# A change to a kernel

A Trainium2 kernel in raw Bass. Each change is traced through the code before it is run; then its result is given, and at the end why.

## The inputs

From the reference program:

~~~python
kernel_name = 'mk_seq_preln_d1_jaxref_r8_88c9b0'
~~~

The reference program's inputs, by name, type and shape:

~~~text
L0_attn_x: float32 [2, 512, 256]
L0_attn_W_qkv: float32 [6144, 256]
L0_attn_conv_w: float32 [6144, 4]
L0_attn_W_ab: float32 [32, 256]
L0_attn_b_ab: float32 [32]
L0_attn_W_g: float32 [2048, 256]
L0_attn_W_o: float32 [256, 2048]
L0_ffn_Wr: float32 [256, 12]
L0_ffn_br: float32 [12]
L0_ffn_w1: float32 [12, 256, 640]
L0_ffn_b1: float32 [12, 640]
L0_ffn_w2: float32 [12, 640, 256]
L0_ffn_b2: float32 [12, 256]
L0_ffn_Wp1: float32 [256, 128]
L0_ffn_bp1: float32 [128]
L0_ffn_Wp2: float32 [128, 1]
L0_ffn_bp2: float32 [1]
~~~

## The kernel

This version passes the check below. Parts that the changes do not touch are left out, as marked.

~~~python
from contextlib import ExitStack
import numpy as np
import concourse.bass as bass
# ... lines 4 to 9 stand in the diff
P = 128
B, SEQ, D = 2, 512, 256
TOK = B * SEQ
NT = TOK // P
NC = SEQ // P
KD = D // P
HEADS = 16
TAPS = 4
HG = 2
GROUPS = HEADS // HG
M = HG * NT
BLK = 32
NB = P // BLK
E, TOPK, I = 12, 3, 640
KI = I // P
LN_EPS = 1e-5
NORM_EPS2 = 1e-24
STREAMS = HG * B
# ... lines 28 to 33 left out
def block_kernel(nc, x, wqkvg, convw, wab, bab, wo, wr, br, w1, b1, w2, b2, wp1, bp1, wp2, bp2, out):
    with ExitStack() as ctx:
        def sb(name, shape, dt=F32):
            return ctx.enter_context(nc.sbuf_tensor(name, shape, dt))
        def sem(name):
            return ctx.enter_context(nc.semaphore(name))
        bank = [ctx.enter_context(nc.psum_tensor(f"bank{i}", [P, 512], F32)) for i in range(8)]
        decay_dram = nc.dram_tensor("decay_rows", [HEADS, TOK], F32).ap()
        chunk_decay_dram = nc.dram_tensor("chunk_decay_rows", [HEADS, NT], F32).ap()
        lower_dram = nc.dram_tensor("lower_blocks", [NB, M, BLK, BLK], F32).ap()
        invT_dram = nc.dram_tensor("inverse_blocks_t", [NB, M, BLK, BLK], F32).ap()
        inv_dram = nc.dram_tensor("inverse_blocks", [NB, M, BLK, BLK], F32).ap()
        resid = sb("resid", [P, NT, D])
        normedT = sb("normedT", [P, KD, TOK])
        ident = sb("ident", [P, P])
        ones = sb("ones", [P, P])
        stats = sb("stats", [P, NT, 6])
# ... lines 51 to 130 stand in the diff
            step(s)
# ... lines 132 to 138 stand in the diff
                                            ALU.subtract, ALU.mult)
            return s
        def wait_alone(eng, what, value):
            value = eng.to_reg(value)
            eng.wait_ge(consts, 9)
            eng.wait_ge(what, value)
        w_in = [sem("w_in_head0"), sem("w_in_head1")]
        decay_in = [sem("decay_in_b0"), sem("decay_in_b1")]
# ... lines 147 to 163 left out
        inverted = sem("inverted")
        inverse_t = sem("inverse_t")
        inv_out, inv_in = sem("inv_out"), sem("inv_in")
        merge_mm = sem("merge_mm")
        merge_v, merge_s = sem("merge_v"), sem("merge_s")
        ks_done, rhs_done, y_done, y_copied = sem("ks_done"), sem("rhs_done"), sem("y_done"), sem("y_copied")
        gain_done, inner_done, inner_scaled = sem("gain_done"), sem("inner_done"), sem("inner_scaled")
        o_done, state_done = sem("o_done"), sem("state_done")
# ... lines 172 to 181 stand in the diff
        ab_ready, ab_z, ab_exp, ab_sig = sem("ab_ready"), sem("ab_z"), sem("ab_exp"), sem("ab_sig")
        rows_ready, rows_sb, decay_cols, chunk_in = sem("rows_ready"), sem("rows_sb"), sem("decay_cols"), sem("chunk_in")
        dram_rows, decay_sb = sem("dram_rows"), sem("decay_sb")
        step1 = sem("step1")
        with nc.Block() as block:
            @block.sync
            def _(sp):
                sp.dma_start(resid[:, :, :], x.rearrange("(n p) d -> p n d", p=P)).then_inc(in_x, 16)
                sp.dma_start(wab_sb[:, :, :], wab).then_inc(in_small, 16)
                sp.dma_start(bab_sb[:, :], bab.partition_broadcast(P)).then_inc(in_small, 16)
# ... lines 192 to 195 left out
                sp.dma_start(chunk_decay[:, :, :], chunk_decay_dram.partition_broadcast(P)).then_inc(chunk_in, 16)
                sp.wait_ge(chunk_in, 16)
            @block.gpsimd
            def _(pool):
# ... lines 200 to 202 left out
                nc.gpsimd.memset(half[:, :], 0.5).then_inc(consts, 1)
                nc.gpsimd.memset(conv_far[:, :, :], 0.0).then_inc(consts, 1)
                nc.gpsimd.memset(invT[:, :, :], 0.0).then_inc(consts, 1)
                nc.gpsimd.memset(inv_low[:, :, :], 0.0).then_inc(consts, 1)
# ... lines 207 to 212 left out
            @block.vector
            def _(dve):
                count = [0]
                def step(ins):
                    count[0] += 1
                    ins.then_inc(step1, 1)
                    dve.wait_ge(step1, count[0])
# ... lines 220 to 226 stand in the diff
                dve.wait_ge(ab_ready, 1)
                dve.wait_ge(in_small, 32)
                nc.vector.tensor_tensor(alpha_beta[:, :, :], bank[4][:, 0:NT * 32].rearrange("p (n h) -> p n h", n=NT),
                                        bab_sb[:, :].unsqueeze(1).to_broadcast([P, NT, 32]), ALU.add).then_inc(ab_z, 1)
                dve.wait_ge(ab_exp, 1)
                step(nc.vector.tensor_scalar(alpha_beta[:, :, :], alpha_beta[:, :, :], 1.0, None, ALU.add))
                nc.vector.reciprocal(alpha_beta[:, :, :], alpha_beta[:, :, :]).then_inc(ab_sig, 1)
                dve.wait_ge(rows_ready, 1)
                for k in range(2):
                    s = nc.vector.tensor_copy(alpha_rows[:, k * 512:(k + 1) * 512], bank[5 + k][0:HEADS, :])
# ... lines 237 to 244 left out
                nc.vector.tensor_tensor_scan(decay_rows, reset_rows, impulse_rows, 0.0, ALU.mult, ALU.add).then_inc(rows_sb, 1)
# ... lines 246 to 253 left out
            def _(act):
                act.wait_ge(consts, 9)
                act.wait_ge(var_ready, 1)
                nc.scalar.activation(rstd[:, :].unsqueeze(2), mean_var[:, :, 1:2], ACT.Sqrt, bias=eps_col[:, :]).then_inc(std_ready, 1)
                act.wait_ge(ab_z, 1)
                nc.scalar.activation(alpha_beta[:, :, :], alpha_beta[:, :, :], ACT.Exp, scale=-1.0).then_inc(ab_exp, 1)
            @block.tensor
            def _(pe):
                pe.wait_ge(consts, 9)
                pe.wait_ge(normed_ready, 1)
                for k in range(KD):
                    for n in range(NT):
                        b_no = 2 * k + n // 4
# ... lines 267 to 290 left out
        def until(eng, what, per, g, k, alone=False):
            if isinstance(g, int) and g * per + k <= 0:
                return
            (wait_alone if alone else type(eng).wait_ge)(eng, what, g * per + (k + 1))
        def tokens(b, c=None):
            return slice(b * SEQ, (b + 1) * SEQ) if c is None else slice(b * SEQ + c * P, b * SEQ + (c + 1) * P)
# ... lines 297 to 302 left out
        with nc.Block() as block:
            @block.sync
            def _(sp):
                def load_w(g, hh):
                    sp.dma_start(w_sb[:, hh, :, :, :], wqkvg[bass.ds(g * HG + hh, 1)].squeeze(0)).then_inc(w_in[hh], 16)
                    sp.dma_start(cw_sb[:, hh, :, :], convw[bass.ds(g * HG + hh, 1)].squeeze(0)).then_inc(w_in[hh], 16)
# ... lines 309 to 311 left out
                def during_front(g, last, sub_g, back_g):
# ... lines 313 to 328 left out
                    sp.wait_ge(blocks_out, g * (16 * NB) + 16 * NB)
# ... lines 330 to 344 left out
                def load_wo(g, par):
                    until(sp, wo_added, 4, g, 0)
                    sp.dma_start(wo_sb[:, par, :, :], wo[bass.ds(g * HG, HG)].rearrange("h e d -> e h d")).then_inc(wo_in, 16)
# ... lines 348 to 365 left out
            def _(pe):
# ... lines 367 to 458 left out
                def back(g, par):
# ... lines 460 to 464 left out
                    for i in range(SLOTS + 3):
# ... lines 466 to 471 left out
                        if 1 <= i <= SLOTS:
# ... lines 473 to 484 left out
                            nc.tensor.matmul(bank[j % 3][:, 0:P], invT[:, m, :], rhs, start=True, stop=True).then_inc(y_done, 1)
# ... lines 486 to 510 left out
                    for n in range(NT):
# ... lines 512 to 514 left out
                        if n % 2:
                            s.then_inc(wo_done, 1)
# ... lines 517 to 530 left out
            def _(act):
                def turn_inverse(g):
                    until(act, inverted, 1, g, 1)
                    nc.scalar.copy(sub_in, sub_inv.rearrange("p a b -> p b a")).then_inc(inverse_t, 1)
                def front(g, par, sub_g):
                    def outer_taps(u):
# ... lines 537 to 545 left out
                        nc.scalar.activation(conv[:, u % 2, :], bank[typ][:, :], ACT.Copy,
                                             scale=cw_sb[:, hh, typ, 3:4]).then_inc(far_done, 1)
                        until(act, near_done, 3 * PAIRS, g, max(u - 1, 0))
                        nc.scalar.activation(conv_far[:, u % 2, 3:512], bank[typ][:, 0:509], ACT.Copy,
                                             scale=cw_sb[:, hh, typ, 0:1]).then_inc(far_done, 1)
                    def silu(u):
# ... lines 552 to 556 left out
                        dst = (qT[:, par, hh, tokens(b)], kT[:, par, hh, tokens(b)], vT[:, p % 2, :])[typ]
                        nc.scalar.activation(dst, conv[:, u % 2, :], ACT.Silu).then_inc(silu_done, 1)
                        if typ == 2:
                            until(act, proj_done, 4 * PAIRS, g, 4 * p + 4)
                            nc.scalar.activation(gated[:, par, hh, tokens(b)], bank[3][:, :], ACT.Silu).then_inc(silu_done, 1)
# ... lines 562 to 578 left out
                def merge(g):
                    until(act, merge_mm, 8, g, 2)
                    nc.scalar.mul(cross[96:128, :, 0:32], blocks_of(bank[2][96:128, :], 32), -1.0).then_inc(merge_s, 1)
                    until(act, merge_mm, 8, g, 3)
                    nc.scalar.copy(inv64[32:64, :, 0:32], blocks_of(bank[6][32:64, :], 32)).then_inc(merge_s, 1)
                    until(act, merge_mm, 8, g, 6)
                    nc.scalar.mul(cross[64:128, 8:16, :], blocks_of(bank[5][64:128, :], 64), -1.0).then_inc(merge_s, 1)
                    until(act, merge_mm, 8, g, 8)
                    nc.scalar.copy(invT[0:64, 8:16, 64:128], blocks_of(bank[0][0:64, :], 64)).then_inc(merge_s, 1)
                def back(g, par):
                    def inner(i):
# ... lines 590 to 592 left out
                        nc.scalar.activation(o_sb[:, i % 2, :], bank[3 + i % 2][:, 0:P], ACT.Copy,
                                             scale=qk_scales[:, par, hh, b * NC + c, 1:2]).then_inc(inner_scaled, 1)
                    for i in range(SLOTS + 1):
                        if i < SLOTS:
                            until(act, y_done, SLOTS, g, i + 1)
                            until(act, inner_done, SLOTS, g, max(i - 1, 0))
                            nc.scalar.copy(y_sb[:, i % 2, :], bank[i % 3][:, 0:P]).then_inc(y_copied, 1)
# ... lines 600 to 615 left out
            def _(pool):
                def front(g, par):
                    def add_outer(u):
                        until(pool, far_done, 6 * PAIRS, g, 2 * u + 2)
                        nc.gpsimd.tensor_tensor(conv[:, u % 2, :], conv[:, u % 2, :], conv_far[:, u % 2, :],
                                                ALU.add).then_inc(near_done, 1)
                    def square(p):
                        hh, b = divmod(p, B)
                        for qk, src in enumerate((qT, kT)):
# ... lines 625 to 627 left out
                            nc.gpsimd.tensor_tensor(squares[:, qk, :], s, s, ALU.mult).then_inc(squared, 1)
                    def roots(p):
                        until(pool, sums_read, PAIRS, g, p + 1)
                        until(pool, post_v, PAIRS, g, p)
                        nc.gpsimd.tensor_tensor(norms[:, 1, :], norms[:, 0, :], half[:, :], ALU.pow).then_inc(rooted, 1)
                    def impulse(p):
# ... lines 634 to 636 left out
                        nc.gpsimd.tensor_tensor(decayed[:, :, :], ident[:, :].unsqueeze(1).to_broadcast([P, NC, P]),
                                                qk_scales[:, par, hh, b * NC:(b + 1) * NC, 3:4].to_broadcast([P, NC, P]),
                                                ALU.mult).then_inc(impulses, 1)
# ... lines 640 to 655 left out
                    nc.gpsimd.memset(sub_inv.rearrange("p a b -> p (a b)")[:, 0:BLK * BLK:BLK + 1], 1.0).then_inc(cleared, 1)
# ... lines 657 to 662 left out
            def _(dve):
                def substitute(g, k):
                    s, part = divmod(k, 2)
# ... lines 666 to 678 left out
                    ins.then_inc(*((sub_step, 1) if k < SUB_STEPS - 1 else (inverted, 1)))
                def front(g, par, sub_g):
                    count = [0]
                    def step(ins):
                        count[0] += 1
                        ins.then_inc(front_step, 1)
                        until(dve, front_step, FRONT_STEPS, g, count[0])
                    def inner_taps(u):
# ... lines 687 to 692 left out
                        nc.vector.scalar_tensor_tensor(conv[:, u % 2, 2:512], bank[typ][:, 0:510],
                                                       cw_sb[:, hh, typ, 1:2], conv[:, u % 2, 2:512],
                                                       ALU.mult, ALU.add).then_inc(conv_done, 1)
                    def scales(p):
# ... lines 697 to 699 left out
                        nc.vector.tensor_scalar(norms[:, 0, :], bank[4][:, 0:8], NORM_EPS2, None, ALU.max).then_inc(sums_read, 1)
                        until(dve, sums_read, PAIRS, g, p + 1)
                        step(nc.vector.reciprocal(sc[:, :, 3:4], norms[:, 0, NC:2 * NC].unsqueeze(2)))
                        nc.vector.tensor_tensor(sc[:, :, 3:4], sc[:, :, 3:4],
                                                alpha_beta[:, b * NC:(b + 1) * NC, bass.ds(g * HG + (HEADS + hh), 1)],
                                                ALU.mult).then_inc(scaled, 1)
# ... lines 706 to 712 left out
                    def chunk_mats(p):
                        hh, b = divmod(p, B)
                        until(dve, impulses, PAIRS, g, p + 1)
                        dve.wait_ge(decay_in[b], g * (16 * HG) + 16 * (hh + 1))
                        step(nc.vector.tensor_tensor_scan(decayed[:, :, :].rearrange("p c t -> p (c t)"), decay_bc[:, b, :],
                                                          decayed[:, :, :].rearrange("p c t -> p (c t)"), 0.0, ALU.mult, ALU.add))
                        for c2 in range(2):
                            until(dve, products, 2 * PAIRS, g, 2 * p + c2 + 1)
                            m = hh * NT + b * NC + 2 * c2
                            nc.vector.tensor_tensor(masks[:, par, m:m + 2, :, :],
                                                    bank[6 + c2][:, :].rearrange("p (c a t) -> p c a t", c=2, a=2),
                                                    decayed[:, 2 * c2:2 * c2 + 2, :].unsqueeze(2).to_broadcast([P, 2, 2, P]),
                                                    ALU.mult).then_inc(post_m, 1)
                        until(dve, turned_k, PAIRS, g, p + 1)
                        nc.vector.tensor_tensor(vk[:, par, 1, hh, b * NC:(b + 1) * NC, :],
                                                bank[4][:, :].rearrange("p (c e) -> p c e", c=NC),
                                                decayed[:, :, P - 1:P].to_broadcast([P, NC, P]), ALU.mult).then_inc(post_k, 1)
# ... lines 730 to 751 left out
                def merge(g):
                    until(dve, merge_mm, 8, g, 1)
                    nc.vector.tensor_scalar(cross[32:64, :, 0:32], blocks_of(bank[0][32:64, :], 32), -1.0, None, ALU.mult).then_inc(merge_v, 1)
                    until(dve, merge_mm, 8, g, 3)
                    nc.vector.tensor_copy(invT[0:32, :, 32:64], blocks_of(bank[4][0:32, :], 32)).then_inc(merge_v, 1)
                    until(dve, merge_mm, 8, g, 4)
                    nc.vector.tensor_copy(invT[64:96, :, 96:128], blocks_of(bank[1][64:96, :], 32)).then_inc(merge_v, 1)
                    until(dve, merge_mm, 8, g, 5)
                    nc.vector.tensor_scalar(cross[64:128, 0:8, :], blocks_of(bank[3][64:128, :], 64), -1.0, None, ALU.mult).then_inc(merge_v, 1)
                    until(dve, merge_mm, 8, g, 7)
                    nc.vector.tensor_copy(invT[0:64, 0:8, 64:128], blocks_of(bank[7][0:64, :], 64)).then_inc(merge_v, 1)
                def back(g, par, sub_g):
                    def right_side(i):
# ... lines 765 to 768 left out
                        nc.vector.scalar_tensor_tensor(rhs_sb[:, i % 2, :], bank[i % 3][:, 0:P],
                                                       neg_decay[:, n, bass.ds(g * HG + hh, 1)], vk[:, par, 0, hh, n, :],
                                                       ALU.mult, ALU.add).then_inc(rhs_done, 1)
                    def gain(i):
                        c, s_no, hh, b, m = slot(i)
                        until(dve, gain_done, KS_SLOTS, g, i + 1)
                        if c == 0:
                            nc.vector.tensor_copy(state[:, s_no, :], bank[5][:, 0:P]).then_inc(state_done, 1)
                        else:
                            nc.vector.scalar_tensor_tensor(state[:, s_no, :], state[:, s_no, :],
                                                           chunk_decay[:, bass.ds(g * HG + hh, 1), b * NC + c], bank[5][:, 0:P],
                                                           ALU.mult, ALU.add).then_inc(state_done, 1)
                    def outputs(i):
                        c, s_no, hh, b, m = slot(i)
                        until(dve, inner_scaled, SLOTS, g, i + 1)
                        nc.vector.scalar_tensor_tensor(o_sb[:, i % 2, :], bank[3 + i % 2][:, P:2 * P],
                                                       qk_scales[:, par, hh, b * NC + c, 2:3], o_sb[:, i % 2, :],
                                                       ALU.mult, ALU.add).then_inc(o_done, 1)
                    def gate(c):
                        until(dve, o_turned, SLOTS, g, 4 * c + 4)
                        v = gated[:, par, :, :].rearrange("p h (b t) -> p h b t", b=B)[:, :, :, c * P:(c + 1) * P]
                        nc.vector.tensor_tensor(v, v, bank[6 + c % 2][:, :].rearrange("p (h b t) -> p h b t", h=HG, b=B),
                                                ALU.mult).then_inc(o_gated, 1)
# ... lines 792 to 803 left out
                    for q in range(4):
# ... lines 805 to 808 left out
                        nc.vector.tensor_tensor(resid[:, 2 * q:2 * q + 2, :], resid[:, 2 * q:2 * q + 2, :],
                                                bank[q][:, :].rearrange("p (n d) -> p n d", n=2), ALU.add).then_inc(wo_added, 1)
# ... lines 811 to 813 left out
                with dve.Fori(0, GROUPS // 2 - 1) as it:
                    for half_no in range(2):
                        g = it * 2 + half_no
                        front(g + 1, 1 - half_no, g)
                        merge(g)
                        back(g, half_no, g + 1)
                front(LAST, 1, LAST - 1)
                merge(LAST - 1)
                back(LAST - 1, 0, LAST)
                for k in range(SUB_STEPS - SUB_FRONT, SUB_STEPS):
# ... lines 824 to 884 stand in the diff
                pe.wait_ge(turned_sb3, 4)
                pe.wait_ge(e_small, 128)
                for n in range(NT):
                    for k in range(KD):
# ... lines 889 to 894 stand in the diff
                for n in range(NT):
                    s = nc.tensor.transpose(bank[6 + n // 4][0:E, (n % 4) * P:(n % 4 + 1) * P], token_w[:, n, :], ident[:, :])
# ... lines 897 to 925 stand in the diff
                            s = nc.tensor.matmul(bank[0][:, k * B + b:k * B + b + 1], acc[:, b * NC + c, k * P:(k + 1) * P], ones[:, 0:1],
                                                 start=c == 0, stop=c == NC - 1)
                s.then_inc(pool_mm, 1)
                pe.wait_ge(pool_sb, 1)
                for k in range(KD):
                    s = nc.tensor.matmul(bank[1][:, 0:B], wp1_sb[:, k, :], pooled[:, k * B:(k + 1) * B], start=k == 0, stop=k == KD - 1)
                s.then_inc(hid_mm, 1)
                pe.wait_ge(hid_sb, 1)
                nc.tensor.matmul(bank[2][:, 0:B], wp2_bc, hidden, start=True, stop=True).then_inc(phi_mm, 1)
# ... lines 935 to 950 stand in the diff
                step(nc.vector.tensor_tensor(logits, bank[4][:, 0:NT * E].rearrange("p (n e) -> p n e", n=NT),
                                             br_sb.unsqueeze(1).to_broadcast([P, NT, E]), ALU.add))
                step(nc.vector.tensor_reduce(row_max, logits, AX.X, ALU.max))
                nc.vector.tensor_tensor(logits, logits, row_max.unsqueeze(2).to_broadcast([P, NT, E]), ALU.subtract).then_inc(shifted, 1)
                dve.wait_ge(exped, 1)
                step(nc.vector.tensor_reduce(row_sum, probs, AX.X, ALU.add))
                step(nc.vector.reciprocal(row_inv, row_sum))
                step(nc.vector.tensor_tensor(probs, probs, row_inv.unsqueeze(2).to_broadcast([P, NT, E]), ALU.mult))
                for n in range(NT):
                    s = nc.vector.max(top8[:, n, :], probs[:, n, :])
                step(s)
                for n in range(NT):
                    s = nc.vector.max_index(top_idx[:, n, :], top8[:, n, :], probs[:, n, :])
                step(s)
                nc.vector.tensor_copy(top_no, top_idx[:, :, :])
                nc.vector.tensor_tensor(top_w, top8[:, :, 0:TOPK], top8[:, :, 0:1].to_broadcast([P, NT, TOPK]), ALU.subtract).then_inc(top_shift, 1)
                dve.wait_ge(top_exp, 1)
                step(nc.vector.tensor_reduce(top_sum, top_w, AX.X, ALU.add))
                step(nc.vector.reciprocal(top_sum, top_sum))
                step(nc.vector.tensor_tensor(top_w, top_w, top_sum.unsqueeze(2).to_broadcast([P, NT, TOPK]), ALU.mult))
                dve.wait_ge(expert_no_ready, 1)
                for k in range(TOPK):
                    one = pick_one if k else picked[:, :, 0:E]
                    step(nc.vector.tensor_tensor(one, expert_no.unsqueeze(1).to_broadcast([P, NT, E]),
                                                 top_no[:, :, k:k + 1].to_broadcast([P, NT, E]), ALU.is_equal))
                    if k:
                        step(nc.vector.tensor_tensor(picked[:, :, 0:E], picked[:, :, 0:E], pick_one, ALU.add))
                        step(nc.vector.tensor_tensor(pick_one, pick_one, top_w[:, :, k:k + 1].to_broadcast([P, NT, E]), ALU.mult))
                        step(nc.vector.tensor_tensor(picked[:, :, E:2 * E], picked[:, :, E:2 * E], pick_one, ALU.add))
# ... lines 980 to 985 stand in the diff
                step(nc.vector.tensor_tensor(expert_w[:, E:2 * E], bank[5][:, E:2 * E], expert_w[:, 0:E], ALU.mult))
                nc.vector.tensor_tensor(token_w, picked[:, :, 0:E], expert_w[:, E:2 * E].unsqueeze(1).to_broadcast([P, NT, E]),
                                        ALU.mult).then_inc(weights_ready, 1)
                dve.wait_ge(wT_ready, 1)
                for k in range(2):
                    s = nc.vector.tensor_copy(token_wT[0:E, k * 512:(k + 1) * 512], bank[6 + k][0:E, :])
# ... lines 992 to 1008 stand in the diff
                nc.vector.tensor_scalar(hidden, bank[1][:, 0:B], bp1_sb, 0.0, ALU.add, ALU.max).then_inc(hid_sb, 1)
                dve.wait_ge(phi_mm, 1)
                nc.vector.tensor_scalar(phi, bank[2][:, 0:B], bp2_sb, None, ALU.add).then_inc(phi_z, 1)
                dve.wait_ge(phi_exp, 1)
                step(nc.vector.tensor_scalar(phi, phi, 1.0, None, ALU.add))
                step(nc.vector.reciprocal(phi, phi))
                step(nc.vector.tensor_scalar(phi, phi, 0.7, -0.8, ALU.is_gt, ALU.mult))
                step(nc.vector.tensor_scalar(phi, phi, 1.0, None, ALU.add))
                for n in range(NT):
                    nc.vector.scalar_tensor_tensor(resid[:, n, :], acc[:, n, :], phi[:, n // NC:n // NC + 1], resid[:, n, :],
                                                   ALU.mult, ALU.add).then_inc(final, 1)
# ... lines 1020 to 1056 left out
~~~

## The check

Each version is built for the chip and then run in the instruction-level simulator with its race detector on. The run must end, and the outputs must be finite and agree with the reference within bounds. A version can fail by a data race, a semaphore race, a deadlock, NaN or inf, wrong values, a read of memory that it has not written, or a refusal by the build. The simulator fills memory that was never written with NaN and refuses most reads of bytes that still belong to an earlier tile.

## Change 1, to the kernel above

~~~diff
--- before.py
+++ after.py
@@ -4,6 +4,7 @@
 from concourse import mybir
 F32 = mybir.dt.float32
 U32 = mybir.dt.uint32
+F32R = mybir.dt.float32r
 ALU = mybir.AluOpType
 ACT = mybir.ActivationFunctionType
 AX = mybir.AxisListType
@@ -51,80 +52,53 @@
         mean_var = sb("mean_var", [P, NT, 2])
         rstd = sb("rstd", [P, NT])
         eps_col = sb("eps_col", [P, 1])
-        wab_sb = sb("wab_sb", [P, KD, 2 * HEADS])
-        bab_sb = sb("bab_sb", [P, 2 * HEADS])
-        alpha_beta = sb("alpha_beta", [P, NT, 2 * HEADS])
-        decay_from_start = sb("decay_from_start", [P, NT, HEADS])
-        neg_decay = sb("neg_decay", [P, NT, HEADS])
-        chunk_decay = sb("chunk_decay", [P, HEADS, NT])
-        qT = sb("qT", [P, 2, HG, TOK])
-        kT = sb("kT", [P, 2, HG, TOK])
-        gated = sb("gated", [P, 2, HG, TOK])
-        vk = sb("vk", [P, 2, 2, HG, NT, P])
-        masks = sb("masks", [P, 2, M, 2, P])
-        invT = sb("invT", [P, M, P])
-        inv_low = sb("inv_low", [P, M, 64])
+        attention_memory = ctx.enter_context(ExitStack())
+        def att_sb(name, shape, dt=F32):
+            return attention_memory.enter_context(nc.sbuf_tensor(name, shape, dt))
+        wab_sb = att_sb("wab_sb", [P, KD, 2 * HEADS])
+        bab_sb = att_sb("bab_sb", [P, 2 * HEADS])
+        alpha_beta = att_sb("alpha_beta", [P, NT, 2 * HEADS])
+        decay_from_start = att_sb("decay_from_start", [P, NT, HEADS])
+        neg_decay = att_sb("neg_decay", [P, NT, HEADS])
+        chunk_decay = att_sb("chunk_decay", [P, HEADS, NT])
+        qT = att_sb("qT", [P, 2, HG, TOK])
+        kT = att_sb("kT", [P, 2, HG, TOK])
+        gated = att_sb("gated", [P, 2, HG, TOK])
+        vk = att_sb("vk", [P, 2, 2, HG, NT, P])
+        masks = att_sb("masks", [P, 2, M, 2, P])
+        invT = att_sb("invT", [P, M, P])
+        inv_low = att_sb("inv_low", [P, M, 64])
         inv64 = inv_low[0:64, :, :]
         inv32 = inv_low[64:96, :, 0:BLK]
-        state = sb("state", [P, STREAMS, P])
-        qk_scales = sb("qk_scales", [P, 2, HG, NT, 4])
-        w_sb = sb("w_sb", [P, 2, KD, 4, P])
-        cw_sb = sb("cw_sb", [P, 2, 3, TAPS])
-        decay_bc = sb("decay_bc", [P, B, SEQ])
-        wo_sb = sb("wo_sb", [P, 2, HG, D])
-        conv = sb("conv", [P, 2, 512])
-        conv_far = sb("conv_far", [P, 2, 512])
-        vT = sb("vT", [P, 2, 512])
-        squares = sb("squares", [P, 2, 512])
-        decayed = sb("decayed", [P, NC, P])
-        norms = sb("norms", [P, 2, 8])
-        half = sb("half", [P, 8])
-        rhs_sb = sb("rhs_sb", [P, 2, P])
-        y_sb = sb("y_sb", [P, 2, P])
-        o_sb = sb("o_sb", [P, 2, P])
-        blocks = sb("blocks", [NB * M, 2, BLK, BLK])
+        state = att_sb("state", [P, STREAMS, P])
+        qk_scales = att_sb("qk_scales", [P, 2, HG, NT, 4])
+        w_sb = att_sb("w_sb", [P, 2, KD, 4, P])
+        cw_sb = att_sb("cw_sb", [P, 2, 3, TAPS])
+        decay_bc = att_sb("decay_bc", [P, B, SEQ])
+        wo_sb = att_sb("wo_sb", [P, 2, HG, D])
+        conv = att_sb("conv", [P, 2, 512])
+        conv_far = att_sb("conv_far", [P, 2, 512])
+        vT = att_sb("vT", [P, 2, 512])
+        squares = att_sb("squares", [P, 2, 512])
+        decayed = att_sb("decayed", [P, NC, P])
+        norms = att_sb("norms", [P, 2, 8])
+        half = att_sb("half", [P, 8])
+        rhs_sb = att_sb("rhs_sb", [P, 2, P])
+        y_sb = att_sb("y_sb", [P, 2, P])
+        o_sb = att_sb("o_sb", [P, 2, P])
+        blocks = att_sb("blocks", [NB * M, 2, BLK, BLK])
         sub_in, sub_inv = blocks[:, 0, :, :], blocks[:, 1, :, :]
-        cross = sb("cross", [P, M, 64])
-        sub_tmp = sb("sub_tmp", [P, 256])
+        cross = att_sb("cross", [P, M, 64])
+        sub_tmp = att_sb("sub_tmp", [P, 256])
         qT_flat = qT[:, :, :, :].rearrange("p s a b -> p (s a b)")
         kT_flat = kT[:, :, :, :].rearrange("p s a b -> p (s a b)")
         alpha_rows, reset_rows, impulse_rows, decay_rows = (qT_flat[0:HEADS, k * TOK:(k + 1) * TOK] for k in range(4))
         chunk_end_rows = kT_flat[0:HEADS, 0:NT]
-        w1_sb = [v[:, 0:KD * I].rearrange("p (k i) -> p k i", k=KD) for v in (qT_flat, kT_flat)]
-        w2_sb = [v[:, KD * I:KD * I + KI * D].rearrange("p (k d) -> p k d", k=KI) for v in (qT_flat, kT_flat)]
-        hT = [masks[:, :, :, :, :].rearrange("p s m a t -> p (s m a t)")[:, 0:KI * TOK].rearrange("p (k t) -> p k t", k=KI),
-              vk[:, :, :, :, :, :].rearrange("p s a h n t -> p (s a h n t)")[:, 0:KI * TOK].rearrange("p (k t) -> p k t", k=KI)]
-        gated_flat = gated[:, :, :, :].rearrange("p s h t -> p (s h t)")
-        acc = gated_flat[:, 0:NT * D].rearrange("p (n d) -> p n d", n=NT)
-        normed = gated_flat[:, NT * D:2 * NT * D].rearrange("p (n d) -> p n d", n=NT)
-        small = vk[:, :, :, :, :, :].rearrange("p s a h n t -> p (s a h n t)")[:, KI * TOK:]
-        def carve():
-            at = [0]
-            def take(*shape):
-                n = int(np.prod(shape))
-                v = small[:, at[0]:at[0] + n]
-                at[0] += n
-                if len(shape) == 2:
-                    v = v.rearrange("p (a b) -> p a b", a=shape[0])
-                return v
-            return take
-        take = carve()
-        wr_sb, br_sb = take(KD, E), take(E)
-        b1_sb, b2_sb = take(E, KI), take(D)
-        wp1_sb, bp1_sb, wp2_sb, bp2_sb = take(KD, P), take(1), take(1), take(1)
-        wp2_bc = take(P)
-        expert_no = take(E)
-        logits, probs = take(NT, E), take(NT, E)
-        row_max, row_sum, row_inv = take(NT), take(NT), take(NT)
-        top8, top_no, top_w = take(NT, 8), take(NT, 8), take(NT, TOPK)
-        top_sum = take(NT)
-        picked = take(NT, 2 * E)
-        pick_one = take(NT, E)
-        pick_sum, expert_w = take(2 * E), take(2 * E)
-        token_w = take(NT, E)
-        token_wT = take(TOK)
-        pooled, hidden, phi = take(2 * KD), take(B), take(B)
-        top_idx = ctx.enter_context(nc.sbuf_tensor("top_idx", [P, NT, 8], U32))
+        normed = gated[:, :, :, :].rearrange("p s h t -> p (s h t)")[:, 0:NT * D].rearrange("p (n d) -> p n d", n=NT)
+        def matmul_parts(out, lhs, rhs, first, last):
+            for i, (a, b) in enumerate(((0, 0), (0, 1), (1, 0))):
+                s = nc.tensor.matmul(out, lhs[a], rhs[b], start=first and i == 0, stop=last and i == 2)
+            return s
         def layernorm(dve, step):
             for n in range(NT):
                 s = nc.vector.bn_stats(stats[:, n, :], resid[:, n, :])
@@ -132,7 +106,7 @@
             for n in range(NT):
                 s = nc.vector.bn_aggr(mean_var[:, n, :], stats[:, n, :])
             return s
-        def apply_norm(dve, step):
+        def apply_norm(dve, step, normed):
             step(nc.vector.reciprocal(rstd[:, :], rstd[:, :]))
             for n in range(NT):
                 s = nc.vector.tensor_scalar(normed[:, n, :], resid[:, n, :], mean_var[:, n, 0:1], rstd[:, n:n + 1],
@@ -172,10 +146,13 @@
         o_turned, o_gated = sem("o_turned"), sem("o_gated")
         wo_done, wo_added = sem("wo_done"), sem("wo_added")
         front_step, sub_step = sem("front_step"), sem("sub_step")
+        h_mm, y_mm, y_acc = sem("h_mm"), sem("y_mm"), sem("y_acc")
+        w_high, w_split = sem("w_high"), sem("w_split")
+        h_relu, h_split = sem("h_relu"), sem("h_split")
         by_group = (proj_done, far_done, near_done, conv_done, silu_done, squared, sums_done, sums_read, rooted, scaled, impulses,
                     turned_v, turned_k, products, post_v, post_k, post_m, cleared, inverted, inverse_t, merge_mm, merge_v, merge_s,
                     ks_done, rhs_done, y_done, y_copied, gain_done, inner_done, inner_scaled, o_done, state_done, o_turned, o_gated,
-                    wo_done, wo_added, front_step, sub_step)
+                    wo_done, wo_added, front_step, sub_step, h_mm, h_relu, h_split, y_mm, y_acc, w_high, w_split)
         in_x, in_small = sem("in_x"), sem("in_small")
         consts, var_ready, std_ready, normed_ready = sem("consts"), sem("var_ready"), sem("std_ready"), sem("normed_ready")
         turned, turned_sb = sem("turned"), sem("turned_sb")
@@ -220,7 +197,7 @@
                 dve.wait_ge(in_x, 16)
                 layernorm(dve, step).then_inc(var_ready, 1)
                 dve.wait_ge(std_ready, 1)
-                apply_norm(dve, step).then_inc(normed_ready, 1)
+                apply_norm(dve, step, normed).then_inc(normed_ready, 1)
                 for k in range(4):
                     dve.wait_ge(turned, k + 1)
                     nc.vector.tensor_copy(normedT[:, k // 2, (k % 2) * 512:(k % 2 + 1) * 512], bank[k][:, :]).then_inc(turned_sb, 1)
@@ -824,61 +801,144 @@
                     substitute(LAST, k)
                 merge(LAST)
                 back(LAST, 1, None)
-        e_small, e_w = sem("e_small"), [sem("e_w_even"), sem("e_w_odd")]
+        attention_memory.close()
+        def moe_sb(name, shape, dt=F32):
+            return sb(name, shape, dt)[tuple(slice(None) for _ in shape)]
+        acc = moe_sb("acc", [P, NT, D])
+        normed_x = moe_sb("normed_x", [P, NT, D])
+        w1_raw, w2_raw = ([moe_sb(f"{w}_raw{par}", shape) for par in range(2)] for w, shape in (("w1", [P, KD, I]), ("w2", [P, KI, D])))
+        w1_sb, w2_sb = ([[moe_sb(f"{w}_{part}{par}", shape, F32R) for part in ("high", "low")] for par in range(2)]
+                        for w, shape in (("w1", [P, KD, I]), ("w2", [P, KI, D])))
+        hT = [[moe_sb(f"hT_{part}{par}", [P, KI, SEQ], F32R) for part in ("high", "low")] for par in range(2)]
+        h_raw = moe_sb("h_raw", [P, 4, SEQ])
+        x_parts = [moe_sb(f"x_{part}", [P, KD, TOK], F32R) for part in ("high", "low")]
+        wr_sb, br_sb = moe_sb("wr_sb", [P, KD, E]), moe_sb("br_sb", [P, E])
+        b1_sb, b2_sb = moe_sb("b1_sb", [P, E, KI]), moe_sb("b2_sb", [P, D])
+        wp1_sb, bp1_sb, wp2_sb, bp2_sb = moe_sb("wp1_sb", [P, KD, P]), moe_sb("bp1_sb", [P, 1]), moe_sb("wp2_sb", [P, 1]), moe_sb("bp2_sb", [P, 1])
+        wp2_bc = moe_sb("wp2_bc", [P, P])
+        expert_no = moe_sb("expert_no", [P, E])
+        logits, probs = moe_sb("logits", [P, NT, E]), moe_sb("probs", [P, NT, E])
+        row_max, row_sum, row_inv = moe_sb("row_max", [P, NT]), moe_sb("row_sum", [P, NT]), moe_sb("row_inv", [P, NT])
+        top8, top_no, top_w = moe_sb("top8", [P, NT, 8]), moe_sb("top_no", [P, NT, 8]), moe_sb("top_w", [P, NT, TOPK])
+        top_idx = moe_sb("top_idx", [P, NT, 8], U32)
+        top_sum = moe_sb("top_sum", [P, NT])
+        picked = moe_sb("picked", [P, NT, 2 * E])
+        pick_one = moe_sb("pick_one", [P, NT, E])
+        pick_sum, expert_w = moe_sb("pick_sum", [P, 2 * E]), moe_sb("expert_w", [P, 2 * E])
+        token_w = moe_sb("token_w", [P, NT, E])
+        token_wT = moe_sb("token_wT", [P, TOK])
+        pooled, hidden, phi = moe_sb("pooled", [P, 2 * KD]), moe_sb("hidden", [P, B]), moe_sb("phi", [P, B])
+        e_small = sem("e_small")
+        w1_in, w2_in = [sem("w1_in_even"), sem("w1_in_odd")], [sem("w2_in_even"), sem("w2_in_odd")]
         var3, std3, normed3, turned3, turned_sb3 = sem("var3"), sem("std3"), sem("normed3"), sem("turned3"), sem("turned_sb3")
         logits_ready, shifted, exped, top_shift, top_exp = sem("logits_ready"), sem("shifted"), sem("exped"), sem("top_shift"), sem("top_exp")
         picks, pick_sums, weights_ready, wT_ready, wT_sb = sem("picks"), sem("pick_sums"), sem("weights_ready"), sem("wT_ready"), sem("wT_sb")
         bias_mm, bias_sb = sem("bias_mm"), sem("bias_sb")
         expert_no_ready = sem("expert_no_ready")
-        h_mm, h_sb, y_mm, y_acc = sem("h_mm"), sem("h_sb"), sem("y_mm"), sem("y_acc")
+        x_high, x_split = sem("x_high"), sem("x_split")
         pool_mm, pool_sb, hid_mm, hid_sb, phi_mm, phi_z, phi_exp = (sem("pool_mm"), sem("pool_sb"), sem("hid_mm"), sem("hid_sb"),
                                                                     sem("phi_mm"), sem("phi_z"), sem("phi_exp"))
         final, stored = sem("final"), sem("stored")
         step3 = sem("step3")
-        H_PER, Y_PER = 2 * KI, NT
+        UNITS, PAIR_UNITS = 2 * E, 4
+        H_PER, Y_PER = KI, NC
+        LAST_PAIR = E // 2 - 1
         with nc.Block() as block:
             @block.sync
             def _(sp):
+                def load_expert(pair, par):
+                    e = pair * 2 + par
+                    until(sp, w_split, 2, e - 1, -1)
+                    sp.dma_start(w1_raw[par], w1[bass.ds(e, 1)].squeeze(0).rearrange("(k p) i -> p k i", p=P)).then_inc(w1_in[par], 16)
+                    until(sp, w_split, 2, e - 1, 0)
+                    sp.dma_start(w2_raw[par], w2[bass.ds(e, 1)].squeeze(0).rearrange("(k p) d -> p k d", p=P)).then_inc(w2_in[par], 16)
                 small_loads = [(wr_sb, wr), (br_sb, br.partition_broadcast(P)), (b1_sb, b1), (b2_sb[0:E, :], b2),
                                (wp1_sb, wp1), (bp1_sb, bp1), (wp2_sb, wp2), (bp2_sb, bp2.partition_broadcast(P))]
-                for dst, src in small_loads:
+                for i, (dst, src) in enumerate(small_loads):
                     sp.dma_start(dst, src).then_inc(e_small, 16)
-                with sp.Fori(0, E // 2) as pair:
+                    if i == 2:
+                        load_expert(0, 0)
+                load_expert(0, 1)
+                with sp.Fori(1, E // 2) as pair:
                     for par in range(2):
-                        sp.wait_ge(y_mm, pair * 2 * Y_PER if par == 1 else pair * 2 * Y_PER)
-                        sp.dma_start(w1_sb[par], w1[bass.ds(pair * 2 + par, 1)].squeeze(0).rearrange("(k p) i -> p k i", p=P)).then_inc(e_w[par], 16)
-                        sp.dma_start(w2_sb[par], w2[bass.ds(pair * 2 + par, 1)].squeeze(0).rearrange("(k p) d -> p k d", p=P)).then_inc(e_w[par], 16)
+                        load_expert(pair, par)
                 sp.wait_ge(final, NT)
                 sp.dma_start(out.rearrange("(n p) d -> p n d", p=P), resid[:, :, :]).then_inc(stored, 16)
                 sp.wait_ge(stored, 16)
             @block.gpsimd
             def _(pool):
+                def high_parts(pair, par):
+                    until(pool, h_mm, 2 * H_PER, pair * 2 + par - 1, 0, alone=True)
+                    wait_alone(pool, w1_in[par], pair * 16 + 16)
+                    nc.gpsimd.tensor_copy(w1_sb[par][0], w1_raw[par]).then_inc(w_high, 1)
+                    until(pool, y_mm, 2 * Y_PER, pair * 2 + par - 1, 0, alone=True)
+                    wait_alone(pool, w2_in[par], pair * 16 + 16)
+                    nc.gpsimd.tensor_copy(w2_sb[par][0], w2_raw[par]).then_inc(w_high, 1)
                 nc.gpsimd.iota(expert_no, pattern=[[1, E]], base=0, channel_multiplier=0,
                                allow_small_or_imprecise_dtypes=True).then_inc(expert_no_ready, 1)
+                pool.wait_ge(w1_in[0], 16)
+                nc.gpsimd.tensor_copy(w1_sb[0][0], w1_raw[0]).then_inc(w_high, 1)
+                for k in range(4):
+                    w = slice((k % 2) * 512, (k % 2 + 1) * 512)
+                    pool.wait_ge(turned_sb3, k + 1)
+                    pool.wait_ge(x_high, k + 1)
+                    nc.gpsimd.tensor_tensor(x_parts[1][:, k // 2, w], normedT[:, k // 2, w], x_parts[0][:, k // 2, w],
+                                            ALU.subtract).then_inc(x_split, 1)
+                pool.wait_ge(w2_in[0], 16)
+                nc.gpsimd.tensor_copy(w2_sb[0][0], w2_raw[0]).then_inc(w_high, 1)
+                high_parts(0, 1)
+                with pool.Fori(1, E // 2) as pair:
+                    for par in range(2):
+                        high_parts(pair, par)
             @block.scalar
             def _(act):
                 act.wait_ge(var3, 1)
                 nc.scalar.activation(rstd[:, :].unsqueeze(2), mean_var[:, :, 1:2], ACT.Sqrt, bias=eps_col[:, :]).then_inc(std3, 1)
+                for k in range(4):
+                    act.wait_ge(turned_sb3, k + 1)
+                    nc.scalar.copy(x_parts[0][:, k // 2, (k % 2) * 512:(k % 2 + 1) * 512], bank[k][:, :]).then_inc(x_high, 1)
                 act.wait_ge(shifted, 1)
                 nc.scalar.activation(probs, logits, ACT.Exp).then_inc(exped, 1)
                 act.wait_ge(top_shift, 1)
                 nc.scalar.activation(top_w, top_w, ACT.Exp).then_inc(top_exp, 1)
+                def hidden_units(pair, q):
+                    for k in range(KI):
+                        until(act, h_split, PAIR_UNITS * H_PER, pair, max(q * H_PER + k - 3, 0), alone=True)
+                        until(act, h_mm, PAIR_UNITS * H_PER, pair, q * H_PER + k + 1, alone=True)
+                        nc.scalar.activation(h_raw[:, (q * KI + k) % 4, :], bank[(q * KI + k) % 4][:, :], ACT.Relu,
+                                             bias=b1_sb[:, bass.ds(pair * 2 + q // 2, 1), k])
+                        nc.scalar.activation(hT[q % 2][0][:, k, :], bank[(q * KI + k) % 4][:, :], ACT.Relu,
+                                             bias=b1_sb[:, bass.ds(pair * 2 + q // 2, 1), k]).then_inc(h_relu, 1)
+                act.wait_ge(e_small, 128)
                 with act.Fori(0, E // 2) as pair:
-                    for par in range(2):
-                        for r in range(H_PER):
-                            k, half_no = divmod(r, 2)
-                            wait_alone(act, h_mm, pair * 2 * H_PER + par * H_PER + r + 1)
-                            nc.scalar.activation(hT[par][:, k, half_no * 512:(half_no + 1) * 512], bank[r % 4][:, :], ACT.Relu,
-                                                 bias=b1_sb[:, bass.ds(pair * 2 + par, 1), k]).then_inc(h_sb, 1)
+                    for q in range(PAIR_UNITS):
+                        hidden_units(pair, q)
                 act.wait_ge(phi_z, 1)
                 nc.scalar.activation(phi, phi, ACT.Exp, scale=-1.0).then_inc(phi_exp, 1)
             @block.tensor
             def _(pe):
+                def first_product(pair, q):
+                    until(pe, w_split, 4, pair, 2 * (q // 2) + 1)
+                    for k in range(KI):
+                        until(pe, h_relu, PAIR_UNITS * H_PER, pair, max(q * H_PER + k - 3, 0))
+                        for kd in range(KD):
+                            s = matmul_parts(bank[(q * KI + k) % 4][:, :], [w[:, kd, k * P:(k + 1) * P] for w in w1_sb[q // 2]],
+                                             [x[:, kd, tokens(q % 2)] for x in x_parts], kd == 0, kd == KD - 1)
+                        s.then_inc(h_mm, 1)
+                def second_product(pair, q):
+                    until(pe, w_split, 4, pair, 2 * (q // 2) + 2)
+                    until(pe, h_split, PAIR_UNITS * H_PER, pair, (q + 1) * H_PER)
+                    for n in range(NC):
+                        until(pe, y_acc, PAIR_UNITS * Y_PER, pair, max(q * Y_PER + n - 3, 0))
+                        for k in range(KI):
+                            s = matmul_parts(bank[4 + n][:, 0:D], [h[:, k, n * P:(n + 1) * P] for h in hT[q % 2]],
+                                             [w[:, k, :] for w in w2_sb[q // 2]], k == 0, k == KI - 1)
+                        s.then_inc(y_mm, 1)
                 pe.wait_ge(normed3, 1)
                 for k in range(KD):
                     for n in range(NT):
                         b_no = 2 * k + n // 4
-                        s = nc.tensor.transpose(bank[b_no][:, (n % 4) * P:(n % 4 + 1) * P], normed[:, n, k * P:(k + 1) * P],
+                        s = nc.tensor.transpose(bank[b_no][:, (n % 4) * P:(n % 4 + 1) * P], normed_x[:, n, k * P:(k + 1) * P],
                                                 ident[:, :])
                         if n % 4 == 3:
                             s.then_inc(turned3, 1)
@@ -889,6 +949,8 @@
                         s = nc.tensor.matmul(bank[4][:, n * E:(n + 1) * E], normedT[:, k, n * P:(n + 1) * P], wr_sb[:, k, :],
                                              start=k == 0, stop=k == KD - 1)
                 s.then_inc(logits_ready, 1)
+                pe.wait_ge(x_split, 4)
+                first_product(0, 0)
                 pe.wait_ge(picks, 1)
                 nc.tensor.matmul(bank[5][:, 0:2 * E], ones[:, :], pick_sum, start=True, stop=True).then_inc(pick_sums, 1)
                 pe.wait_ge(weights_ready, 1)
@@ -897,29 +959,20 @@
                 s.then_inc(wT_ready, 1)
                 pe.wait_ge(wT_sb, 1)
                 for n in range(NT):
-                    s = nc.tensor.matmul(bank[n // 2][:, (n % 2) * D:(n % 2 + 1) * D], token_wT[0:E, n * P:(n + 1) * P], b2_sb[0:E, :],
+                    s = nc.tensor.matmul(bank[4 + n // 2][:, (n % 2) * D:(n % 2 + 1) * D], token_wT[0:E, n * P:(n + 1) * P], b2_sb[0:E, :],
                                          start=True, stop=True)
                     if n % 2:
                         s.then_inc(bias_mm, 1)
                 pe.wait_ge(bias_sb, 4)
-                with pe.Fori(0, E // 2) as pair:
-                    for par in range(2):
-                        pe.wait_ge(e_w[par], pair * 32 + 32)
-                        for r in range(H_PER):
-                            k, half_no = divmod(r, 2)
-                            pe.wait_ge(h_sb, pair * 2 * H_PER + max(par * H_PER + r - 3, 0))
-                            for kd in range(KD):
-                                s = nc.tensor.matmul(bank[r % 4][:, :], w1_sb[par][:, kd, k * P:(k + 1) * P],
-                                                     normedT[:, kd, half_no * 512:(half_no + 1) * 512], start=kd == 0, stop=kd == KD - 1)
-                            s.then_inc(h_mm, 1)
-                        pe.wait_ge(h_sb, pair * 2 * H_PER + (par + 1) * H_PER)
-                        for n in range(NT):
-                            pe.wait_ge(y_acc, pair * 2 * Y_PER + max(par * Y_PER + n - 3, 0))
-                            for k in range(KI):
-                                s = nc.tensor.matmul(bank[4 + n % 4][:, 0:D], hT[par][:, k, n * P:(n + 1) * P], w2_sb[par][:, k, :],
-                                                     start=k == 0, stop=k == KI - 1)
-                            s.then_inc(y_mm, 1)
-                pe.wait_ge(y_acc, E * Y_PER)
+                with pe.Fori(0, LAST_PAIR) as pair:
+                    for q in range(PAIR_UNITS):
+                        first_product(pair + (q + 1) // PAIR_UNITS, (q + 1) % PAIR_UNITS)
+                        second_product(pair, q)
+                for q in range(PAIR_UNITS):
+                    if q < PAIR_UNITS - 1:
+                        first_product(LAST_PAIR, q + 1)
+                    second_product(LAST_PAIR, q)
+                until(pe, y_acc, Y_PER, UNITS, 0)
                 for k in range(KD):
                     for b in range(B):
                         for c in range(NC):
@@ -935,16 +988,35 @@
             @block.vector
             def _(dve):
                 count = [0]
+                def low_part(low, whole, high):
+                    return nc.vector.tensor_tensor(low, whole, high, ALU.subtract)
+                def weights(pair, par, which):
+                    until(dve, w_high, 4, pair, 2 * par + which + 1)
+                    low_part((w1_sb, w2_sb)[which][par][1], (w1_raw, w2_raw)[which][par], (w1_sb, w2_sb)[which][par][0]).then_inc(w_split, 1)
+                def hidden_units(pair, q):
+                    for k in range(KI):
+                        until(dve, h_relu, PAIR_UNITS * H_PER, pair, q * H_PER + k + 1)
+                        low_part(hT[q % 2][1][:, k, :], h_raw[:, (q * KI + k) % 4, :], hT[q % 2][0][:, k, :]).then_inc(h_split, 1)
+                def accumulate(pair, q):
+                    for n in range(NC):
+                        done = q * Y_PER + n
+                        until(dve, y_mm, PAIR_UNITS * Y_PER, pair, done + 1)
+                        until(dve, y_acc, PAIR_UNITS * Y_PER, pair, max(done - NT + 1, 0))
+                        row = (q % 2) * NC + n
+                        nc.vector.scalar_tensor_tensor(acc[:, row, :], bank[4 + n][:, 0:D],
+                                                       token_w[:, row, bass.ds(pair * 2 + q // 2, 1)], acc[:, row, :],
+                                                       ALU.mult, ALU.add).then_inc(y_acc, 1)
                 def step(ins):
                     count[0] += 1
                     ins.then_inc(step3, 1)
                     dve.wait_ge(step3, count[0])
                 layernorm(dve, step).then_inc(var3, 1)
                 dve.wait_ge(std3, 1)
-                apply_norm(dve, step).then_inc(normed3, 1)
+                apply_norm(dve, step, normed_x).then_inc(normed3, 1)
                 for k in range(4):
                     dve.wait_ge(turned3, k + 1)
                     nc.vector.tensor_copy(normedT[:, k // 2, (k % 2) * 512:(k % 2 + 1) * 512], bank[k][:, :]).then_inc(turned_sb3, 1)
+                weights(0, 0, 0)
                 dve.wait_ge(e_small, 128)
                 nc.vector.tensor_copy(wp2_bc, wp2_sb.to_broadcast([P, P]))
                 dve.wait_ge(logits_ready, 1)
@@ -980,6 +1052,8 @@
                     else:
                         step(nc.vector.tensor_tensor(picked[:, :, E:2 * E], one, top_w[:, :, 0:1].to_broadcast([P, NT, E]), ALU.mult))
                 nc.vector.tensor_reduce(pick_sum, picked.rearrange("p n e -> p e n"), AX.X, ALU.add).then_inc(picks, 1)
+                hidden_units(0, 0)
+                weights(0, 0, 1)
                 dve.wait_ge(pick_sums, 1)
                 step(nc.vector.tensor_scalar(expert_w[:, 0:E], bank[5][:, 0:E], 1.0, None, ALU.max))
                 step(nc.vector.reciprocal(expert_w[:, 0:E], expert_w[:, 0:E]))
@@ -992,17 +1066,19 @@
                 s.then_inc(wT_sb, 1)
                 for q in range(4):
                     dve.wait_ge(bias_mm, q + 1)
-                    nc.vector.tensor_copy(acc[:, 2 * q:2 * q + 2, :], bank[q][:, :].rearrange("p (n d) -> p n d", n=2)).then_inc(bias_sb, 1)
+                    nc.vector.tensor_copy(acc[:, 2 * q:2 * q + 2, :], bank[4 + q][:, :].rearrange("p (n d) -> p n d", n=2)).then_inc(bias_sb, 1)
                 dve.wait_ge(bias_sb, 4)
-                with dve.Fori(0, E // 2) as pair:
-                    for par in range(2):
-                        for n in range(NT):
-                            done = par * Y_PER + n
-                            dve.wait_ge(y_mm, pair * 2 * Y_PER + done + 1)
-                            dve.wait_ge(y_acc, pair * 2 * Y_PER + max(done - NT + 1, 0))
-                            nc.vector.scalar_tensor_tensor(acc[:, n, :], bank[4 + n % 4][:, 0:D],
-                                                           token_w[:, n, bass.ds(pair * 2 + par, 1)], acc[:, n, :],
-                                                           ALU.mult, ALU.add).then_inc(y_acc, 1)
+                with dve.Fori(0, LAST_PAIR) as pair:
+                    for q in range(PAIR_UNITS):
+                        weights(pair + (q // 2 + 1) // 2, (q // 2 + 1) % 2, q % 2)
+                        hidden_units(pair + (q + 1) // PAIR_UNITS, (q + 1) % PAIR_UNITS)
+                        accumulate(pair, q)
+                for q in range(PAIR_UNITS):
+                    if q < 2:
+                        weights(LAST_PAIR, 1, q)
+                    if q < PAIR_UNITS - 1:
+                        hidden_units(LAST_PAIR, q + 1)
+                    accumulate(LAST_PAIR, q)
                 dve.wait_ge(pool_mm, 1)
                 nc.vector.tensor_scalar(pooled, bank[0][:, 0:2 * KD], 1.0 / SEQ, None, ALU.mult).then_inc(pool_sb, 1)
                 dve.wait_ge(hid_mm, 1)
~~~

### Trace

1. Hunks in order.
 - `F32R` dtype name added.
 - Attention buffers move to `att_sb`, on an inner `ExitStack`. The MoE views on them are removed, `normed` keeps its view on `gated`, and `matmul_parts` issues three matmuls.
 - `apply_norm` takes `normed` as an argument.
 - Seven semaphores are added to `by_group`: `h_mm, h_relu, h_split, y_mm, y_acc, w_high, w_split`.
 - `attention_memory.close()`, then MoE buffers through `moe_sb`, with raw, high and low weights, `h_raw` (4 slots) and `hT` (2).
 - SP: `load_expert`. Pool: high parts and the low part of x. ACT: high part of x, two Relus per chunk.
 - PE: `first_product` on banks 0-3, `second_product` on banks 4-7, bias moved to banks 4-7.
 - DVE: `weights`, `hidden_units`, `accumulate`.

2. Does `until` wait one too many? It skips when `g` is a Python int and `g * per + k <= 0`, and otherwise waits for `g * per + (k + 1)`. The passing `scales` increments `sums_read` and at once has DVE wait with `k = p + 1`, so value p+2 after p+1 increments. That runs only if `by_group` semaphores start at one. The line that adds the one is left out, but all seven new semaphores used with `until` are in that tuple. `w1_in`, `w2_in`, `x_high` and `x_split` are outside it and are waited on with plain values. Effective counts below subtract the one.

3. Do the new buffers collide with old tenants? `close()` comes after the attention block, and the new users are in a later `nc.Block()`. No SBUF buffer is printed between the attention allocations and the close. `resid`, `normedT`, `ident`, `ones`, `stats`, `rstd` and `eps_col` stay outside the inner stack. `half` and `normed` have no use in the last block, which uses `normed_x`. Large sizes per partition: persistent about 17.3 KiB; acc and normed_x 16; raw weights 20; split weights 40; hT 40; h_raw 8; x_parts 16; the small ones about 11. That is near 168 KiB against about 208 KiB, so space closes.

4. Raw weight reload. For e=2, `until(sp, w_split, 2, e - 1, -1)` needs 1 increment, which is `weights(0,0,0)`, the reader of `w1_raw[0]`. The w2 wait needs 2. For e=11 they need 19 and 20, the two increments of expert 9. DVE has waited on `w_high`, so Pool's read is finished too. e=0 and e=1 skip the wait on unused buffers. Only one DMA per `w1_in[par]` is in flight, because its successor waits for consumption; 16, 32, ... are therefore unambiguous.

5. Split weight reuse. Pool waits `h_mm` 10(e-1) before w1: e=2 needs 10, both units of expert 0; e=11 needs 100, through expert 9. For w2 it waits `y_mm` 8(e-1): 8 at e=2 and 80 at e=11. DVE writes the low half only after `w_high`, hence after the same PE reads. PE waits `w_split` 4·pair+2(q//2)+1 for w1 and +2 for w2, matching DVE's order w1 even, w2 even, w1 odd, w2 odd. Each high write is therefore ordered before PE as well.

6. x parts. DVE copies bank k to `normedT`, then ACT waits `turned_sb3` k+1 and reads the same bank, so ACT and DVE do not overlap on it. Pool waits both `turned_sb3` and `x_high`, then writes the low half. PE waits `x_split` 4 before `first_product(0,0)`, which also covers all ACT reads of banks 0-3. Pool reads each partition where it was written by other engines under a semaphore, so no cross-core hazard arises.

7. Hidden ring. Chunk i=q*5+k uses bank i%4 and h_raw slot i%4; a pair has 20 chunks, so slots line up across pairs. PE waits `h_relu` i-3, releasing the bank of chunk i-4; ACT waits `h_split` i-3. At i=4 that is 1 and at i=19 it is 16. Across a pair, max(...,0) waits for all 20 of the old pair, which is stricter. The first Relu carries no increment: can DVE read `h_raw` early? The second Relu follows it on ACT, and `h_relu` fires on the second's completion. The Trainium skill's PSUM page gives ScalarE a strict FIFO queue. `layernorm` uses the same shape, one increment on the last of several writes. That closes it on in-order completion, the less explicit part of the argument.

8. `hT[q % 2]` reuse. PE order is fp0, fp1, sp0, fp2, sp1, fp3, sp2, then the next fp0, sp3. ACT's write for unit 2 waits `h_mm` of its own chunk, issued after sp0. The Trainium skill's TensorE page says matmuls start and complete in program order, so sp0 has finished reading. DVE's low write follows `h_relu`. The reader waits `h_split` (q+1)*5, covering high and low.

9. Start-up deadlock? Pool's first copy needs only the DMA, and DVE's `weights(0,0,0)` needs that copy. PE computes logits, then fp0, which can stall at chunk 4 for `h_relu` 1. ACT reaches its loop after `exped` and `top_exp`, whose DVE producers need logits and Pool's first copy, and for `top_exp` also `exped`. At chunk 4 ACT needs `h_split` 1, and DVE reaches `hidden_units(0,0)` after raising `picks`. PE then meets `picks`. DVE's `weights(0,0,1)` needs Pool's second increment, which depends on x parts and a load. No cycle.

10. Loop deadlock? DVE q=0 needs odd w1: Pool wants h_mm 20·pair, already reached. q=1 needs odd w2: y_mm 16·pair, which DVE has already accumulated. q=2 needs next even w1: h_mm 20·pair+10, reached once PE runs fp1. q=3 needs next even w2: y_mm 16·pair+8, reached by sp1, which DVE has already accumulated. PE's fp for the next pair sits at q=3 and needs DVE's q=2 weights. DVE's `hidden_units(q+1)` precedes `accumulate(q)`, matching PE's fp(q+1) before sp(q). The epilogue keeps the order, with odd weights at q=0,1 only. DVE totals 24 for `w_split` and Pool 24 for `w_high`. No cycle closes.

11. Banks 4-7. Bias overwrites logits, pick and transpose results after `wT_sb`, by which time DVE has read them all. PE waits `bias_sb` 4 before sp0. Bank 4+n is reused after y_acc q*4+n-3, the previous unit's n. The acc row is the unit two back: done-7, exact. Token rows are (q%2)*4+n and the x slice is `tokens(q % 2)`, in agreement. The final wait is 24·4=96 accumulates, after which banks 0-2 are idle because each accumulate lies behind its Relus.

12. Legality and value. Both matmul operands are F32R and written as such by Pool, ACT or DVE; output is an fp32 bank, at most 512 columns. Pool touches SBUF only. DVE inputs all start at partition 0. `start` is set on the first of three parts at k=0 only, one group per bank. High·high, high·low and low·high are summed, with only low·low dropped. The Trainium skill gives no rounding rule for float32r; if the write rounds, as the split assumes, the result is close to fp32.

13. No failure follows from the printed lines. The riskiest access is DVE's read of `h_raw`, closed by the second Relu's `.then_inc(h_relu, 1)` behind the first on ACT. Remaining doubt lies in the unseen bias line, float32r handling and negative offsets in loop expressions. The forecast is a pass.

Verdict before the run: it passes the check (chance of passing: 82 in 100).

### Result

The version passed the check.

## Why change 1 passed

A near version failed with a data race:

~~~text
PsumBankConflict: PSUM bank conflict (core 0): Activation READ(bank0) and the earlier DVE READ(bank0) both use PSUM bank 0, partitions 0-31, and nothing orders them: the earlier instruction is DVE instruction #1435 and engine Activation is only synchronized with DVE instructions through #1434.
Prior Instruction I-8387 : DVE TensorCopy wait:S[turned3]>=1 out=[dt.float32@normedT_set:[[2048, 128], [1, 512]]] in=[dt.float32@bank0_set:[[512, 128], [1, 512]]]  update:S[turned_sb3]++1
Current Instruction I-7123 : ACT TensorCopy wait:S[turned3]>=1 out=[dt.float32r@x_high_set:[[2048, 128], [1, 512]]] in=[dt.float32@bank0_set:[[512, 128], [1, 512]]]  update:S[x_high]++1
~~~

From that version to this one:

~~~diff
--- before.py
+++ after.py
@@ -869,9 +869,9 @@
             def _(pool):
                 def high_parts(pair, par):
-                    until(pool, h_mm, 2 * H_PER, pair * 2 + par - 1, 0)
-                    pool.wait_ge(w1_in[par], pair * 16 + 16)
+                    until(pool, h_mm, 2 * H_PER, pair * 2 + par - 1, 0, alone=True)
+                    wait_alone(pool, w1_in[par], pair * 16 + 16)
                     nc.gpsimd.tensor_copy(w1_sb[par][0], w1_raw[par]).then_inc(w_high, 1)
-                    until(pool, y_mm, 2 * Y_PER, pair * 2 + par - 1, 0)
-                    pool.wait_ge(w2_in[par], pair * 16 + 16)
+                    until(pool, y_mm, 2 * Y_PER, pair * 2 + par - 1, 0, alone=True)
+                    wait_alone(pool, w2_in[par], pair * 16 + 16)
                     nc.gpsimd.tensor_copy(w2_sb[par][0], w2_raw[par]).then_inc(w_high, 1)
                 nc.gpsimd.iota(expert_no, pattern=[[1, E]], base=0, channel_multiplier=0,
@@ -896,5 +896,5 @@
                 nc.scalar.activation(rstd[:, :].unsqueeze(2), mean_var[:, :, 1:2], ACT.Sqrt, bias=eps_col[:, :]).then_inc(std3, 1)
                 for k in range(4):
-                    act.wait_ge(turned3, k + 1)
+                    act.wait_ge(turned_sb3, k + 1)
                     nc.scalar.copy(x_parts[0][:, k // 2, (k % 2) * 512:(k % 2 + 1) * 512], bank[k][:, :]).then_inc(x_high, 1)
                 act.wait_ge(shifted, 1)
~~~

The easiest place to break is the new ScalarE copy into `x_parts[0]`. It reads `bank[k][:, :]`, the bank VectorE reads for `normedT`. The passing version keeps them apart with `act.wait_ge(turned_sb3, k + 1)`, because `turned_sb3` is incremented by the VectorE copy itself, so ScalarE starts on bank k after VectorE has finished.

The near version had `act.wait_ge(turned3, k + 1)` there. VectorE's copy waits on `turned3` too, so one TensorE increment released both readers. The message names the pair: I-8387, DVE TensorCopy, and I-7123, ACT TensorCopy, both `wait:S[turned3]>=1`, both on bank 0. Banks 1 to 3 use the same lines, so the same conflict there is likely.

The deciding rule is the Trainium skill's PSUM page: two engines on one bank × quadrant at once collide, reads against reads included, with possible wrong data. The message applies the same rule. The kernel before the change had no ScalarE read of these banks at this point.

The rest of the new pipeline closes by count. PE's `h_relu` and ScalarE's `h_split` waits release ring entries four chunks back, `y_acc` releases banks 4 to 7, and `x_split` at 4 holds `first_product(0, 0)` until ScalarE's reads of banks 0 to 3 are done.

The trace in hindsight. The forecast was right. Step 6 decided it: "ACT waits `turned_sb3` k+1 and reads the same bank", exactly the line the near version lacked. The recounts agree: 24 increments each of `w_split` and `w_high`, 96 accumulates, `w_split` 19 and 20 for expert 11, about 168 KiB of SBUF.

Step 2 rested on the left-out line that sets the `by_group` start value, inferred from `sums_read`. Step 7 rested on in-order completion in ScalarE, which the strict FIFO wording does not spell out. The run settles both in the simulator, along with the float32r handling and loop offsets doubted in step 13. For the chip, the completion order behind the single `h_relu` increment was not run.

To carry over. When a change adds a second engine reading a PSUM bank that another engine already drains, check that one reader waits on the other's completion and not on the shared producer, since two reads of one bank × quadrant also collide.
